# A change to a kernel

A Trainium2 kernel in Tile. Each change is traced through the code before it is run; then its result is given, and at the end why.

## The inputs

From the reference program:

~~~python
kernel_name = 'mk_gnn_ffn_d4_gnn_r8_4c58d2'
~~~

The reference program's inputs, by name, type and shape:

~~~text
x: float32 [6250, 256]
src: int32 [100000]
dst: int32 [100000]
edge_attr_64: float32 [100000, 64]
node_vec1: float32 [6250, 1]
L0_gnn_ln_gamma: float32 [256]
L0_gnn_ln_beta: float32 [256]
L0_gnn_Wq: float32 [256, 256]
L0_gnn_bq: float32 [256]
L0_gnn_Wk: float32 [256, 256]
L0_gnn_bk: float32 [256]
L0_gnn_Wv: float32 [256, 256]
L0_gnn_bv: float32 [256]
L0_gnn_Wskip: float32 [256, 256]
L0_gnn_bskip: float32 [256]
L0_ffn_gamma: float32 [256]
L0_ffn_beta: float32 [256]
L0_ffn_Wr: float32 [256, 8]
L0_ffn_br: float32 [8]
L0_ffn_W1: float32 [8, 256, 512]
L0_ffn_b1: float32 [8, 512]
L0_ffn_W2: float32 [8, 512, 256]
L0_ffn_b2: float32 [8, 256]
L1_gnn_w0: float32 [256, 256]
L1_gnn_w1: float32 [256, 256]
L1_ffn_W_gat: float32 [256, 16]
L1_ffn_att_src: float32 [4, 4]
L1_ffn_att_dst: float32 [4, 4]
L1_ffn_b_gat: float32 [16]
L1_ffn_ln_gamma: float32 [16]
L1_ffn_ln_beta: float32 [16]
L1_ffn_W1: float32 [4, 256, 512]
L1_ffn_b1: float32 [4, 512]
L1_ffn_W2: float32 [4, 512, 256]
L1_ffn_b2: float32 [4, 256]
L1_ffn_edge_index: int32 [2, 131072]
L2_gnn_W_self: float32 [256, 256]
L2_gnn_W_func: float32 [256, 256]
L2_gnn_W_att: float32 [1, 576]
L2_ffn_router_w: float32 [8, 256]
L2_ffn_w1: float32 [8, 256, 256]
L2_ffn_b1: float32 [8, 256]
L2_ffn_w2: float32 [8, 256, 256]
L2_ffn_b2: float32 [8, 256]
L3_gnn_weight: float32 [256, 256]
L3_gnn_attn_l: float32 [4, 64]
L3_gnn_attn_r: float32 [4, 64]
L3_ffn_gate_w: float32 [256, 8]
L3_ffn_gate_b: float32 [8]
L3_ffn_w1: float32 [8, 256, 1024]
L3_ffn_b1: float32 [8, 1024]
L3_ffn_w2: float32 [8, 1024, 256]
L3_ffn_b2: float32 [8, 256]
~~~

## The kernel

This version passes the check below. Parts that the changes do not touch are left out, as marked.

~~~python
import math
from contextlib import ExitStack
import concourse.bass as bass
import concourse.tile as tile
from concourse import mybir
from concourse.bass import ds
# ... lines 7 to 12 stand in the diff
PSUM = bass.MemoryType.PSUM
DRAM = bass.MemoryType.DRAM
N = 6250
D = 256
NT = 49
NP = NT * 128
LAST = N - 128 * (NT - 1)
E0 = 100000
E1 = 131072
CH = 256
# ... lines 23 to 25 left out
FAR = 1 << 20
TOKG = [(g * 4, min(4, NT - g * 4)) for g in range((NT + 3) // 4)]
# ... lines 28 to 30 left out
    return bass.AP(tensor=a.tensor, offset=a.offset + off, ap=[[0, 128], [1, n]])
class Kern:
    def __init__(self, tc, ctx, A, out):
        self.tc, self.nc, self.ctx, self.A, self.out = tc, tc.nc, ctx, A, out
        self.keep = ctx.enter_context(tc.tile_pool(name="keep", bufs=1))
        self.dram = ctx.enter_context(tc.tile_pool(name="dram", bufs=1, space=DRAM))
        self.constants()
    def constants(self):
        nc, keep = self.nc, self.keep
        jp = keep.tile([128, 128], I, name="jp")
        nc.gpsimd.iota(jp, pattern=[[1, 128]], base=0, channel_multiplier=-1)
        self.ident = keep.tile([128, 128], F, name="ident")
        nc.vector.tensor_scalar(self.ident, jp, 0.0, None, op0=ALU.is_equal)
        self.identb = keep.tile([128, 128], BF, name="identb")
        nc.vector.tensor_scalar(self.identb, jp, 0.0, None, op0=ALU.is_equal)
        self.before = keep.tile([128, 128], F, name="before")
        nc.vector.tensor_scalar(self.before, jp, 0.0, None, op0=ALU.is_gt)
        self.ones = keep.tile([128, 128], F, name="ones")
        nc.vector.memset(self.ones, 1.0)
        self.iota = keep.tile([128, 128], F, name="iota")
        nc.gpsimd.iota(self.iota, pattern=[[1, 128]], base=0, channel_multiplier=0,
                       allow_small_or_imprecise_dtypes=True)
        self.iotab = keep.tile([128, 128], BF, name="iotab")
# ... lines 54 to 56 left out
    def load_x(self, pool):
        nc, x = self.nc, self.A["x"]
        X = self.X = pool.tile([128, NT, D], F, name="X")
# ... lines 60 to 65 left out
    def rstd(self, pool, mv, name, n=NT):
# ... lines 67 to 77 left out
        mv = pool.tile([128, NT, 2], F, name=name + "mv")
# ... lines 79 to 81 left out
    def norm_stats2(self, pool, work, name):
        mv, rs = self.norm_stats(pool, work, name)
        mv2 = pool.tile([128, NT, 2], F, name=name + "mv2")
        for t in range(NT):
            xn = work.tile([128, D], F, name="xn")
            self.norm(xn, self.X[:, t, :], mv, rs, t)
            self.stats(work, mv2, t, xn)
        return (mv, rs), (mv2, self.rstd(pool, mv2, name + "rs2"))
# ... lines 90 to 92 left out
    def col(self, pool, a, name, n, eng=None):
        t = pool.tile([128, n], F, name=name)
        with self.nc.allow_non_contiguous_dma(reason="a short vector"):
            (eng or self.nc.sync).dma_start(t, a.rearrange("(k p) -> p k", p=128))
        return t
# ... lines 98 to 106 left out
    def bucket_sort(self, ctx, keep, nm, key, oth, E, clamp=None):
        tc, nc = self.tc, self.nc
        parts = 128 if E % 128 == 0 else 125
        C, NCH = E // parts, n_chunks(E)
        NB = NCH * CH // 128
        sl = keep.tile([128, NB, 2], F, name=nm + "sl")
        cb = keep.tile([1, NCH], I, name=nm + "cb")
        used = keep.tile([1, 1], I, name=nm + "us")
        sld = self.dram.tile([128 * NB, 2], F, name=nm + "sld")
        pool = ctx.enter_context(tc.tile_pool(name=nm + "k", bufs=1, side="right"))
        pl = pool.tile([128, C, 2], F, name="pl")
        hi = pool.tile([128, C], F, name="hi")
        base = pool.tile([128, NT], F, name="base")
# ... lines 120 to 126 left out
            ki = wp.tile([128, C], I, name="ki")
            oi = wp.tile([128, C], I, name="oi")
# ... lines 129 to 149 left out
            ni = wp.tile([128, NT], I, name="ni")
            nc.vector.tensor_scalar(ni, pe[:, 64:64 + NT], float(CH - 1), None, op0=ALU.add)
            nc.vector.tensor_scalar(ni, ni, CH.bit_length() - 1, None, op0=ALU.arith_shift_right)
            nf = wp.tile([128, NT], F, name="nf")
# ... lines 154 to 164 left out
            io = wp.tile([NT, NCH], F, name="io")
# ... lines 166 to 176 left out
        return dict(sl=sl, idx=sl.bitcast(I), cb=cb, used=used, NCH=NCH, nm=nm, C=C, pl=pl, hi=hi,
                    base=base, sld=sld)
    def bucket_place(self, ctx, S):
        tc, nc = self.tc, self.nc
        nm, C, pl, hi, base, sl, sld = (S[k] for k in ("nm", "C", "pl", "hi", "base", "sl", "sld"))
        NB = S["NCH"] * CH // 128
        ri = ctx.enter_context(tc.tile_pool(name=nm + "r", bufs=1, side="right")).tile(
            [128, C], I, name="ri")
        with tc.tile_pool(name=nm + "v", bufs=1, side="right") as wp:
            eq = wp.tile([128, C], F, name="eq")
            pos = wp.tile([128, C], F, name="pos")
            cs = wp.tile([128, C], F, name="cs")
            nc.vector.memset(pos, 0.0)
            one = self.ones[:, 0:1].to_broadcast([128, C])
            for b in range(NT):
                nc.vector.tensor_scalar(eq, hi, float(b), None, op0=ALU.is_equal)
                nc.vector.tensor_tensor_scan(cs, one, eq, base[:, b:b + 1],
                                             op0=ALU.mult, op1=ALU.add)
                yield
                nc.vector.tensor_mul(cs, cs, eq)
                nc.vector.tensor_add(pos, pos, cs)
                yield
            nc.vector.tensor_copy(ri, pos)
            nc.vector.tensor_scalar(cs.bitcast(I), ri, 127, None, op0=ALU.bitwise_and)
            nc.vector.tensor_scalar(pos.bitcast(I), ri, 7, None, op0=ALU.arith_shift_right)
            nc.vector.tensor_copy(eq, cs.bitcast(I))
            nc.vector.tensor_copy(cs, pos.bitcast(I))
            nc.vector.scalar_tensor_tensor(eq, eq, float(NB), cs, op0=ALU.mult, op1=ALU.add)
            nc.vector.tensor_scalar(hi, hi, float(NT), float(FAR), op0=ALU.is_ge, op1=ALU.mult)
            nc.vector.tensor_add(ri, eq, hi)
        for c in range(C):
            s = nc.gpsimd.indirect_dma_start(
                out=sld, out_offset=bass.IndirectOffsetOnAxis(ap=ri[:, c:c + 1], axis=0),
                in_=pl[:, c, :], in_offset=None, bounds_check=128 * NB - 1, oob_is_err=False)
            tc.declare_no_dep(s.ins, group=nm + "sc", reason="each edge has a row of its own")
            tc.add_to_no_dep_group(nm + "sc", s.ins)
            if c % 5 in (1, 4):
# ... lines 214 to 219 stand in the diff
        NCH, P = R + NT - 1, 125
        C = E // P
        sl = keep.tile([128, NCH * 2, 3], F, name=nm + "sl")
        cb = keep.tile([1, NCH], I, name=nm + "cb")
        ed = self.dram.tile([R * CH, 3], I, name=nm + "ed")
        with ExitStack() as cx:
            wp = cx.enter_context(tc.tile_pool(name=nm + "w", bufs=1))
            pl = wp.tile([128, C, 3], I, name="pl")
            ki = wp.tile([P, C], I, name="ki")
            oi = wp.tile([P, C], I, name="oi")
            nc.sync.dma_start(ki, key.rearrange("(p c) -> p c", p=P))
            nc.scalar.dma_start(oi, oth.rearrange("(p c) -> p c", p=P))
            nc.vector.tensor_copy(pl[:P, :, 0], oi)
# ... lines 233 to 250 left out
                bp = pp.tile([128, 512], F, name="bp")
# ... lines 252 to 254 left out
        _, v = nc.values_load_multi_w_load_instructions(
            nbad[0:1, 0:1], min_val=0, max_val=E,
            skip_runtime_bounds_check_because="a count of edges")
# ... lines 258 to 263 left out
        with ExitStack() as cx:
            wp = cx.enter_context(tc.tile_pool(name=nm + "x", bufs=1))
            rp = cx.enter_context(tc.tile_pool(name=nm + "y", bufs=2))
# ... lines 267 to 294 left out
                first = rp.tile([128, 1], F, name="first")
# ... lines 296 to 302 left out
                base = rp.tile([128, 1], F, name="base")
# ... lines 304 to 318 left out
        return dict(sl=sl, idx=sl.bitcast(I), cb=cb, NCH=NCH)
    def radix(self, nm, src, dst, E, K, digit):
        tc, nc = self.tc, self.nc
        P = 125
        C = E // P
# ... lines 324 to 363 left out
    def edge_terms(self, out):
        tc, nc, A = self.tc, self.nc, self.A
        C, n = E0 // 125, 50
        ea = A["edge_attr_64"].rearrange("(p c) j -> p c j", p=125)
        with tc.tile_pool(name="ea", bufs=2) as ep:
# ... lines 369 to 376 left out
    def gather(self, out, table, idx):
        return self.nc.gpsimd.indirect_dma_start(
            out=out, out_offset=None, in_=table,
            in_offset=bass.IndirectOffsetOnAxis(ap=idx, axis=0))
    def buckets(self, S, c, group=8):
# ... lines 382 to 387 left out
    def seg_softmax(self, ctx, S, H, VW, width, table, scores, acc, nm, voff=0, beside=()):
        tc, nc = self.tc, self.nc
        gp = ctx.enter_context(tc.tile_pool(name="gat", bufs=4))
        wp = ctx.enter_context(tc.tile_pool(name="att", bufs=2))
        sp = ctx.enter_context(tc.tile_pool(name="atts", bufs=4))
# ... lines 393 to 397 left out
            row = gp.tile([128, 2, width], F, name="row")
# ... lines 399 to 435 left out
        self.nc.vector.tensor_scalar(mb, self.iota, S["sl"][:, 2 * c + k, 1:2], NEG,
                                     op0=ALU.not_equal, op1=ALU.mult)
# ... lines 438 to 444 left out
    def stage1(self, S, other):
        tc, nc, A = self.tc, self.nc, self.A
# ... lines 447 to 449 left out
        with ExitStack() as big:
# ... lines 451 to 468 left out
                    hT = wp.tile([128, 2, 512], F, name="hT")
# ... lines 470 to 479 left out
                        kp = pp.tile([128, 2, 512], F, name="kp")
# ... lines 481 to 496 left out
            bp = big.enter_context(tc.tile_pool(name="s1", bufs=1, side="right"))
            acc = bp.tile([128, NT, 4, 65], F, name="acc")
            nm = bp.tile([128, NT, 4], F, name="nm")
            nc.gpsimd.memset(acc, 0.0)
            nc.gpsimd.memset(nm, FLOOR)
            with ExitStack() as cx:
# ... lines 503 to 514 left out
                    P = ps.tile([128, 2, 2, 2, 128], F, name="P")
# ... lines 516 to 531 left out
                steps = self.bucket_place(cx, other)
# ... lines 533 to 537 left out
            X = self.load_x(self.ctx.enter_context(tc.tile_pool(name="x", bufs=1)))
            with ExitStack() as cx:
                mp = cx.enter_context(tc.tile_pool(name="s1e", bufs=1))
                wp = cx.enter_context(tc.tile_pool(name="s1ew", bufs=3))
                rl = self.divisor(mp, acc[:, :, :, 64], "rl")
                mv, rs = self.norm_stats(mp, wp, "s1b")
                for t in range(NT):
# ... lines 545 to 547 left out
                    nc.vector.tensor_mul(u, acc[:, t, :, :64],
                                         rl[:, t, :].unsqueeze(2).to_broadcast([128, 4, 64]))
                    uf = u.rearrange("p h c -> p (h c)")
                    nc.vector.tensor_add(uf, uf, sk)
                    xn = wp.tile([128, D], F, name="xn")
# ... lines 553 to 561 stand in the diff
            with ExitStack() as cx:
                mp = cx.enter_context(tc.tile_pool(name="s3st", bufs=1))
                wp = cx.enter_context(tc.tile_pool(name="s3w", bufs=3))
                pp = cx.enter_context(tc.tile_pool(name="s3p", bufs=2, space=PSUM))
                W = self.kxm(mp, "W01", [A["L1_gnn_w0"], A["L1_gnn_w1"]])
                mv, rs = self.norm_stats(mp, wp, "s3")
                for t in range(NT):
                    hT = self.norm_T(wp, pp, mv, rs, t)
# ... lines 570 to 595 stand in the diff
    def norm_T(self, wp, pp, mv, rs, t, xn=None):
        nc = self.nc
        if xn is None:
            xn = wp.tile([128, D], F, name="xn")
        self.norm(xn, self.X[:, t, :], mv, rs, t)
        tps = pp.tile([128, 2, 128], F, name="tps")
        for k in range(2):
            nc.tensor.transpose(tps[:, k, :], xn[:, k * 128:(k + 1) * 128], self.ident)
        hT = wp.tile([128, 2, 128], F, name="hT")
        nc.scalar.activation(hT, tps, AF.Copy)
        return hT
    def norm_cols(self, wp, pp, out, t0, n, norms, affine=None, residual=False,
                  store=None):
        nc, X = self.nc, self.X
        tps = pp.tile([128, 2, 512], F, name="tps4", bufs=1)
        for i in range(n):
            t = t0 + i
            xn = wp.tile([128, D], F, name="xn")
            self.norm(xn, X[:, t, :], *norms[0], t)
            for mr in norms[1:]:
                self.norm(xn, xn, *mr, t)
            for k in range(2):
                nc.tensor.transpose(tps[:, k, i * 128:(i + 1) * 128],
                                    xn[:, k * 128:(k + 1) * 128], self.ident)
            if residual:
                nc.vector.tensor_add(X[:, t, :], X[:, t, :], xn)
            if store is not None:
                nc.sync.dma_start(store[t * 128:(t + 1) * 128, :], xn)
        for k in range(2):
            if affine is None:
                nc.scalar.activation(out[:, k], tps[:, k, :n * 128], AF.Copy)
            else:
                nc.scalar.activation(out[:, k], tps[:, k, :n * 128], AF.Identity,
                                     scale=affine[0][:, k:k + 1], bias=affine[1][:, k:k + 1])
    def logits(self, mp, pp, xT, w, E, bias=None):
        nc = self.nc
        wt = self.kxm(mp, "wg", [w])
        L = mp.tile([128, NT, E], F, name="L")
        lp = pp.tile([128, 512], F, name="lp", bufs=1)
        lv = lp[:, :NT * E].rearrange("p (t e) -> p t e", e=E)
        for t in range(NT):
            for k in range(2):
                nc.tensor.matmul(lv[:, t, :], xT[:, k, t * 128:(t + 1) * 128], wt[:, k, :],
                                 start=(k == 0), stop=(k == 1))
        if bias is None:
            nc.vector.tensor_copy(L, lv)
        else:
            bt = mp.tile([128, E], F, name="bg")
            nc.scalar.dma_start(bt, row_bc(bias, E))
            nc.vector.tensor_add(L, lv, bt.unsqueeze(1).to_broadcast([128, NT, E]))
        return L
# ... lines 647 to 669 left out
    def gates(self, mp, L, E, soft):
        nc = self.nc
        m1, o1 = self.top(mp, L, E, "t1")
        nc.vector.scalar_tensor_tensor(L, o1, NEG, L, op0=ALU.mult, op1=ALU.add)
        m2, o2 = self.top(mp, L, E, "t2")
        s = mp.tile([128, NT], F, name="gsum")
        if soft:
            nc.vector.tensor_sub(m2, m2, m1)
            nc.scalar.activation(m2, m2, AF.Exp)
            nc.vector.memset(m1, 1.0)
        nc.vector.tensor_add(s, m1, m2)
        if not soft:
            nc.vector.tensor_scalar(s, s, 1e-12, None, op0=ALU.max)
        nc.vector.reciprocal(s, s)
# ... lines 684 to 695 stand in the diff
        r = mp.tile([n, 128], F, name="b1r")
        nc.scalar.dma_start(r, b.rearrange("e (k p) -> (e k) p", p=128))
        bp = pp.tile([128, 512], F, name="lp", bufs=1)
        nc.tensor.transpose(bp[:, :n], r, self.ident[:n, :n])
# ... lines 700 to 757 stand in the diff
        at = [bp.tile([128, NT], I, name="at%d" % j) for j in range(2)]
        tok = bp.tile([128, R], I, name="tok")
        eb = bp.tile([1, NS], I, name="eb")
        with ExitStack() as cx:
            mp = cx.enter_context(tc.tile_pool(name="slm", bufs=1))
            wp = cx.enter_context(tc.tile_pool(name="slw", bufs=2))
            pp = cx.enter_context(tc.tile_pool(name="slp", bufs=1, space=PSUM))
            wide = [128, NT, E]
            oh = mp.tile(wide, F, name="ohs")
            nc.vector.tensor_add(oh, ones[0], ones[1])
            ohf = oh.rearrange("p t e -> p (t e)")
            inn = pp.tile([128, 512], F, name="inn")
            nc.tensor.matmul(inn[:, :NT * E], self.before, ohf, start=True, stop=True)
            tot = pp.tile([128, 512], F, name="tots")
            nc.tensor.matmul(tot[:, :NT * E], self.ones, ohf, start=True, stop=True)
            cnt = mp.tile([128, E, NT], F, name="cnts")
# ... lines 774 to 776 left out
            ni = mp.tile([128, E], I, name="nis")
# ... lines 778 to 822 left out
                ol = wp.tile([128, 128, G], BF, name="ol")
                nc.vector.tensor_tensor(ol, io, spread(lane, 128), ALU.is_equal)
                orr = wp.tile([128, 2, R, G], BF, name="orr")
# ... lines 826 to 835 left out
    def routed(self, xd, ones, shares, E, H, W, b2, affine=None):
        tc, nc, X = self.tc, self.nc, self.X
        KH = H // 128
        NS = (2 * NP + E * (CH - 1)) // CH
        O2, O3 = 2 * H, 2 * H + KH * D
        yd = self.dram.tile([NS * CH, D], F, name="yd%d_%d" % (E, H))
        with ExitStack() as big:
            bp = big.enter_context(tc.tile_pool(name="rt", bufs=1))
            at, tok, eb = self.slots2(bp, ones, E, NS)
            with ExitStack() as cx:
# ... lines 846 to 849 left out
                def second(c, hT, w, bb):
                    y = wp.tile([128, 2, D], F, name="yr")
                    for i in range(2):
                        yp = pp.tile([128, D], F, name="yp")
                        for k in range(KH):
                            nc.tensor.matmul(yp, hT[:, k, i * 128:(i + 1) * 128],
                                             w[:, O2 + k * D:O2 + (k + 1) * D],
                                             start=(k == 0), stop=(k == KH - 1))
                        nc.vector.tensor_add(y[:, i], yp, bb)
                    nc.sync.dma_start(yd[c * CH:(c + 1) * CH, :].rearrange("(i p) d -> p i d", p=128), y)
                held = None
                for c in range(NS):
# ... lines 862 to 869 left out
                    bb = ww.tile([128, D], F, name="br")
# ... lines 871 to 881 left out
                    else:
                        for k in range(2):
                            nc.scalar.activation(xe[:, k], tps[:, k], AF.Identity,
                                                 scale=affine[0][:, k:k + 1],
                                                 bias=affine[1][:, k:k + 1])
                    hT = wp.tile([128, KH, CH], F, name="hr")
                    for m in range(KH):
                        hp = pp.tile([128, CH], F, name="hp")
                        for k in range(2):
                            nc.tensor.matmul(hp, w[:, k * H + m * 128:k * H + (m + 1) * 128],
                                             xe[:, k], start=(k == 0), stop=(k == 1))
                        nc.scalar.activation(hT[:, m], hp, AF.Gelu, bias=w[:, O3 + m:O3 + m + 1])
                    if held is not None:
                        second(*held)
                    held = (c, hT, w, bb)
                second(*held)
            with ExitStack() as cx:
                wp = cx.enter_context(tc.tile_pool(name="rtc", bufs=6))
                for t in range(NT):
                    for j in range(2):
                        y = wp.tile([128, D], F, name="yc%d" % j)
# ... lines 903 to 928 stand in the diff
        def scores(c, row, b, wp, sp):
            dd = sp.tile([128, 2 * H], F, name="dd")
            nc.vector.tensor_copy(dd, DD[:, ds(b, 1), :].rearrange("p o h -> p (o h)"))
            s = source(c, row, sp)
            P = ps.tile([128, H, 2, 128], F, name="P")
            mb = [self.mask(sp, S, c, k) for k in range(2)]
            for h0 in range(0, H, nh):
                for k in range(2):
                    nc.tensor.matmul(P[:, h0:h0 + nh, k, :], mb[k],
                                     self.identb.unsqueeze(1).to_broadcast([128, nh, 128]),
# ... lines 939 to 954 left out
    def parts(self, out, r, x):
        nc = self.nc
        nc.scalar.activation(out[0], x, AF.Copy)
        nc.vector.tensor_sub(r, x, out[0])
        nc.scalar.activation(out[1], r, AF.Copy)
        nc.vector.tensor_sub(out[2], r, out[1])
    def edges4(self, cx, S, td, DD, acc, M, EC=48, G=4):
        tc, nc = self.tc, self.nc
        NCH, B = S["NCH"], 2 * G
        kp = cx.enter_context(tc.tile_pool(name="e4k", bufs=1))
        gp = cx.enter_context(tc.tile_pool(name="e4g", bufs=6))
        wp = cx.enter_context(tc.tile_pool(name="e4w", bufs=3))
        sp = cx.enter_context(tc.tile_pool(name="e4s", bufs=4))
        ep_ = cx.enter_context(tc.tile_pool(name="e4e", bufs=2))
        ps = cx.enter_context(tc.tile_pool(name="e4p", bufs=2, space=PSUM))
        pt = cx.enter_context(tc.tile_pool(name="e4t", bufs=1, space=PSUM))
        locb = kp.tile([128, S["NCH"] * 2], BF, name="locb4")
        nc.vector.tensor_copy(locb, S["sl"][:, :, 1])
# ... lines 973 to 975 left out
        nc.gpsimd.iota(kb, pattern=[[0, 1]], base=0, channel_multiplier=1)
# ... lines 977 to 984 left out
        sel = kp.tile([96, B, 128], BF, name="sel4")
# ... lines 986 to 1147 left out
        tc, nc, A = self.tc, self.nc, self.A
# ... lines 1149 to 1168 left out
                    xT = m1.tile([128, 2, NP], F, name="xT")
# ... lines 1170 to 1219 left out
        tc, nc, A, X = self.tc, self.nc, self.A, self.X
# ... lines 1221 to 1258 left out
                    nc.vector.tensor_add(s, row[:, :, D + 1:D + 2], S["sl"][:, 2 * c:2 * c + 2, 2:3])
# ... lines 1260 to 1267 left out
                none = mp.tile([128, NT], F, name="none")
# ... lines 1269 to 1286 left out
        tc, nc, A = self.tc, self.nc, self.A
# ... lines 1288 to 1304 left out
        tc, nc, A, X = self.tc, self.nc, self.A, self.X
# ... lines 1306 to 1325 left out
                xp = pp.tile([128, D], F, name="xp")
# ... lines 1327 to 1352 left out
    def stage8(self):
        tc, nc, A, X = self.tc, self.nc, self.A, self.X
        g = lambda n: A["L3_ffn_" + n]
        E, H = 8, 1024
# ... lines 1357 to 1362 left out
        with ExitStack() as big:
            bp = big.enter_context(tc.tile_pool(name="s8", bufs=1))
# ... lines 1365 to 1434 left out
                def second(e, s0, w, hT, w2, b2):
                    for i in range((w + 127) // 128):
                        n = min(128, w - i * 128)
                        yp = pp.tile([128, D], F, name="yp")
                        for k in range(KH):
                            nc.tensor.matmul(yp[:n], hT[:, k, i * 128:i * 128 + n], w2[:, k, :],
                                             start=(k == 0), stop=(k == KH - 1))
                        y = wp.tile([128, D], F, name="y8", bufs=4)
                        nc.vector.tensor_add(y[:n], yp[:n], b2[:n])
                        r = e * CAP + s0 + i * 128
                        nc.sync.dma_start(yd[r:r + n, :], y[:n])
# ... lines 1446 to 1477 left out
            with ExitStack() as cx:
                mp = cx.enter_context(tc.tile_pool(name="s8e", bufs=1))
                wp = cx.enter_context(tc.tile_pool(name="s8f", bufs=4))
                to = []
# ... lines 1482 to 1485 left out
                for t in range(NT):
# ... lines 1487 to 1489 left out
                    for i in range(3):
# ... lines 1491 to 1496 left out
                        nc.vector.copy_predicated(y, bad, to[i])
                    nc.vector.tensor_add(X[:, t, :], X[:, t, :], y)
    def store_x(self):
# ... lines 1500 to 1502 left out
                              X[:, t:t + 8, :])
        nc.sync.dma_start(self.out[(NT - 1) * 128:N, :], X[:LAST, NT - 1, :])
# ... lines 1505 to 1526 stand in the diff
    import concourse.bacc as bacc
    from concourse.bass_utils import run_bass_kernel_spmd
    nc = bacc.Bacc("TRN2", target_bir_lowering=False, num_devices=1)
    arrays, A = {}, {}
    for name, a in inputs.items():
        if name in UNUSED:
            continue
        a = np.asarray(a)
        if name in TRANSPOSED:
            name, a = name + "_T", a.T
        a = np.ascontiguousarray(a)
# ... lines 1538 to 1544 stand in the diff
        a = np.ascontiguousarray(np.concatenate(
            [cut(w1), cut(w2), b1.reshape(E, H // 128, 128).transpose(0, 2, 1)], axis=2))
        arrays[f"in_{name}_dram"] = a
        A[name] = nc.dram_tensor(f"in_{name}_dram", a.shape, F, kind="ExternalInput").ap()
    out = nc.dram_tensor("out_0_dram", (N, D), F, kind="ExternalOutput").ap()
    with tile.TileContext(nc) as tc, ExitStack() as ctx:
        build(tc, ctx, A, out)
    r = run_bass_kernel_spmd(nc, [arrays], core_ids=[0])
    return r.results[0]["out_0_dram"]
~~~

## The check

Each version is built for the chip and then run in the instruction-level simulator with its race detector on. The run must end, and the outputs must be finite and agree with the reference within bounds. A version can fail by a data race, a semaphore race, a deadlock, NaN or inf, wrong values, a read of memory that it has not written, or a refusal by the build. The simulator fills memory that was never written with NaN and refuses most reads of bytes that still belong to an earlier tile. Tile gives a tile its slot at its first write; tiles of one tag take their slots in the order in which the code first writes them, while other ready work may be reordered; a deadlock over slots is found when the kernel is built. The race detector takes semaphore waits and drains, with what follows from them, as order. Queue order serves between TensorE's matmuls and transposes, except in the row-tile case below; on another engine it does not order a compute instruction's write after an earlier compute instruction's read, whatever the distance. It also counts as data races, when nothing orders them, two engines on one PSUM bank and 32-partition quadrant, reads included; two matmuls from different row tiles of one tiling mode into one bank and quadrant; and two Pool instructions in which different Q7 cores both read or both write the same 16 partitions, the cores being counted from each operand's start partition. A wait on an engine's compute instruction covers its earlier compute instructions. Most reads of SBUF or PSUM bytes last written under another tensor's name are refused, padding included.

## Change 1, to the kernel above

~~~diff
--- before.py
+++ after.py
@@ -7,6 +7,8 @@
 F = mybir.dt.float32
 I = mybir.dt.int32
 BF = mybir.dt.bfloat16
+H16 = mybir.dt.float16
+I16 = mybir.dt.int16
 AF = mybir.ActivationFunctionType
 ALU = mybir.AluOpType
 AX = mybir.AxisListType
@@ -214,6 +216,236 @@
                 yield
         nc.gpsimd.dma_start(sl.rearrange("p b w -> p (b w)"),
                             sld.rearrange("(p b) w -> p (b w)", p=128))
+    def bucket_move(self, cx, keep, nm, key, oth, E, clamp=None, BT=6):
+        tc, nc = self.tc, self.nc
+        P = 128 if E % 128 == 0 else 125
+        C = E // P
+        NG = -(-C // ((128 * 128 - 7 * NT) // P))
+        GC = -(-C // NG)
+        W = (P * GC + 7 * NT + 127) // 128
+        NCH = (E + 7 * NT * NG + NT * (CH - 1)) // CH
+        NB = 2 * NCH
+        groups = [(g, g * GC, min(GC, C - g * GC)) for g in range(NG)]
+        sl = keep.tile([128, NB, 2], F, name=nm + "sl")
+        cb = keep.tile([1, NCH], I, name=nm + "cb")
+        used = keep.tile([1, 1], I, name=nm + "us")
+        sld = self.dram.tile([NB * 16, 8], I, name=nm + "sld")
+        self.made[nm] = dict(sl=sl, idx=sl.bitcast(I), cb=cb, used=used, NCH=NCH)
+        kp = cx.enter_context(tc.tile_pool(name=nm + "k", bufs=1))
+        wp = cx.enter_context(tc.tile_pool(name=nm + "w", bufs=2))
+        pp = cx.enter_context(tc.tile_pool(name=nm + "p", bufs=1, space=PSUM))
+        one = kp.tile([128, 128], H16, name="one16")
+        bef = kp.tile([128, 128], H16, name="bef16")
+        idt = kp.tile([128, 2, 128], H16, name="idt16")
+        nc.vector.memset(one, 1.0)
+        nc.vector.tensor_copy(bef, self.before)
+        nc.vector.tensor_copy(idt[:, 0], self.ident)
+        nc.vector.tensor_scalar(idt[:, 1], self.ident, 128.0, None, op0=ALU.mult)
+        ko = kp.tile([128, 2 * NT - 1], H16, name="ko16")
+        nc.vector.memset(ko, 0.0)
+        nc.vector.memset(ko[:, NT - 1:NT], 1.0)
+        iot = kp.tile([128, 128, BT], H16, name="iot16")
+        nc.vector.tensor_copy(iot, self.iota.unsqueeze(2).to_broadcast([128, 128, BT]))
+        ki = kp.tile([128, C], I, name="ki")
+        oi = kp.tile([128, C], I, name="oi")
+        if P < 128:
+            nc.vector.memset(ki[96:128], NP)
+            nc.vector.memset(oi[96:128], 0)
+        nc.sync.dma_start(ki[:P], key.rearrange("(p c) -> p c", p=P))
+        nc.scalar.dma_start(oi[:P], oth.rearrange("(p c) -> p c", p=P))
+        hi = kp.tile([128, C], H16, name="hi16")
+        v2 = kp.tile([128, 2, C], H16, name="v16")
+        pos = kp.tile([128, C], F, name="pos")
+        posi = pos.bitcast(I)
+        nc.vector.memset(posi, 0)
+        for h in range(0, NB, C):
+            n = min(C, NB - h)
+            nc.sync.dma_start(sld.rearrange("(p b) w -> p (b w)", p=128)[:, h:h + n], posi[:, :n])
+        nc.vector.tensor_scalar(posi, ki, 7, None, op0=ALU.arith_shift_right)
+        nc.vector.tensor_copy(hi, posi)
+        nc.vector.tensor_scalar(ki, ki, 127, None, op0=ALU.bitwise_and)
+        if clamp is None:
+            nc.vector.tensor_scalar(pos, oi, 128.0, 1.0, op0=ALU.mult, op1=ALU.add)
+        else:
+            nc.vector.tensor_scalar(pos, oi, float(clamp), 128.0, op0=ALU.min, op1=ALU.mult)
+            nc.vector.tensor_scalar(pos, pos, 1.0, None, op0=ALU.add)
+        nc.vector.tensor_add(oi, pos, ki)
+        nc.vector.tensor_scalar(ki, oi, 10, None, op0=ALU.arith_shift_right)
+        nc.vector.tensor_copy(v2[:, 0], ki)
+        nc.vector.tensor_scalar(ki, oi, 1023, None, op0=ALU.bitwise_and)
+        nc.vector.tensor_copy(v2[:, 1], ki)
+        yield
+        halves = [(h, min(512, C - h)) for h in range(0, C, 512)]
+        big = pp.tile([128, 2, 512], F, name="big")
+        small = lambda: pp.tile([128, 512], F, name="small")
+        def isb(b):
+            q = wp.tile([128, C], H16, name="isb")
+            nc.vector.tensor_scalar(q, hi, float(b), None, op0=ALU.is_equal)
+            return q
+        for b in range(NT):
+            q = isb(b)
+            for i, (h, n) in enumerate(halves):
+                nc.tensor.matmul(big[:NT, i, :n], ko[:, NT - 1 - b:2 * NT - 1 - b], q[:, h:h + n],
+                                 start=(b == 0), stop=(b == NT - 1))
+            yield
+        cnt = kp.tile([NT, C], F, name="cnt")
+        for i, (h, n) in enumerate(halves):
+            nc.scalar.activation(cnt[:, h:h + n], big[:NT, i, :n], AF.Copy)
+        keepon = oi.bitcast(F)[:NT]
+        nc.vector.memset(keepon, 1.0)
+        for g, c0, n in groups:
+            nc.vector.memset(keepon[:, c0:c0 + 1], 0.0)
+        inc = ki.bitcast(F)[:NT]
+        nc.vector.tensor_tensor_scan(inc, keepon, cnt, 0.0, op0=ALU.mult, op1=ALU.add)
+        n8i = kp.tile([NT, NG], I, name="n8i")
+        for g, c0, n in groups:
+            nc.vector.tensor_scalar(n8i[:, g:g + 1], inc[:, c0 + n - 1:c0 + n], 7.0, None, op0=ALU.add)
+        nc.vector.tensor_scalar(n8i, n8i, 3, None, op0=ALU.arith_shift_right)
+        n8 = kp.tile([NT, NG], F, name="n8")
+        nc.vector.tensor_copy(n8, n8i)
+        yield
+        t = small()
+        nc.tensor.matmul(t[:NT, :NG], self.before[:NT, :NT], n8, start=True, stop=True)
+        l8 = kp.tile([NT, NG], F, name="l8")
+        nc.vector.tensor_copy(l8, t[:NT, :NG])
+        run = kp.tile([NT, NG], F, name="run8")
+        nc.vector.tensor_tensor_scan(run, self.ones[:NT, :NG], n8, 0.0, op0=ALU.mult, op1=ALU.add)
+        ni = kp.tile([NT, 1], I, name="ni")
+        nc.vector.tensor_scalar(ni, run[:, NG - 1:NG], float(CH // 8 - 1), None, op0=ALU.add)
+        nc.vector.tensor_scalar(ni, ni, (CH // 8).bit_length() - 1, None, op0=ALU.arith_shift_right)
+        nf = kp.tile([NT, 1], F, name="nf")
+        nc.vector.tensor_copy(nf, ni)
+        t = small()
+        nc.tensor.matmul(t[:NT, 0:1], self.before[:NT, :NT], nf, start=True, stop=True)
+        nc.tensor.matmul(t[:1, 4:5], nf, self.ones[:NT, 0:1], start=True, stop=True)
+        cbeg = kp.tile([NT, 1], F, name="cbeg")
+        nc.vector.tensor_copy(cbeg, t[:NT, 0:1])
+        nc.vector.tensor_copy(used, t[:1, 4:5])
+        far = kp.tile([NT, NG], F, name="far8")
+        nc.vector.tensor_sub(far, run, n8)
+        nc.vector.tensor_sub(far, far, l8)
+        nc.vector.scalar_tensor_tensor(far, cbeg.to_broadcast([NT, NG]), float(CH // 8), far,
+                                       op0=ALU.mult, op1=ALU.add)
+        yield
+        cend = kp.tile([NT, 1], F, name="cend")
+        nc.vector.tensor_add(cend, cbeg, nf)
+        io = oi.bitcast(F)[:NT, :NCH]
+        nc.gpsimd.iota(io, pattern=[[1, NCH]], base=0, channel_multiplier=0,
+                       allow_small_or_imprecise_dtypes=True)
+        nc.vector.tensor_scalar(io, io, cend, None, op0=ALU.is_ge)
+        for h in range(0, NCH, 512):
+            n = min(512, NCH - h)
+            t = small()
+            nc.tensor.matmul(t[:1, :n], self.ones[:NT, 0:1], io[:, h:h + n], start=True, stop=True)
+            nc.vector.tensor_scalar(cb[:, h:h + n], t[:1, :n], float(NT - 1), None, op0=ALU.min)
+        yield
+        nc.vector.tensor_sub(inc, inc, cnt)
+        for g, c0, n in groups:
+            nc.vector.scalar_tensor_tensor(inc[:, c0:c0 + n], l8[:, g:g + 1].to_broadcast([NT, n]), 8.0,
+                                           inc[:, c0:c0 + n], op0=ALU.mult, op1=ALU.add)
+        ci = cnt.bitcast(I)
+        rl = kp.tile([128, 2, C], H16, name="rl16")
+        first = rl[:NT]
+        nc.vector.tensor_copy(ci, inc)
+        nc.vector.tensor_scalar(oi[:NT], ci, 7, None, op0=ALU.arith_shift_right)
+        nc.vector.tensor_copy(first[:, 1], oi[:NT])
+        nc.vector.tensor_scalar(oi[:NT], ci, 127, None, op0=ALU.bitwise_and)
+        nc.vector.tensor_copy(first[:, 0], oi[:NT])
+        nc.vector.memset(pos, float(1 << 15))
+        yield
+        for b in range(NT):
+            q = isb(b)
+            for i, (h, n) in enumerate(halves):
+                nc.tensor.matmul(big[:, i, :n], bef, q[:, h:h + n], start=True, stop=False)
+                for j in range(2):
+                    nc.tensor.matmul(big[:, i, :n], idt[:NT, j, b:b + 1].to_broadcast([NT, 128]),
+                                     first[:, j, h:h + n], start=False, stop=(j == 1))
+                nc.vector.copy_predicated(pos[:, h:h + n], q.bitcast(I16)[:, h:h + n], big[:, i, :n])
+            yield
+        nc.vector.tensor_copy(ki, pos)
+        nc.vector.tensor_scalar(oi, ki, 7, None, op0=ALU.arith_shift_right)
+        nc.vector.tensor_copy(rl[:, 1], oi)
+        nc.vector.tensor_scalar(oi, ki, 127, None, op0=ALU.bitwise_and)
+        nc.vector.tensor_copy(rl[:, 0], oi)
+        q8 = kp.tile([128, 16], F, name="q8")
+        nc.gpsimd.iota(q8, pattern=[[1, 16]], base=0, channel_multiplier=16,
+                       allow_small_or_imprecise_dtypes=True)
+        yield
+        for g, c0, n in groups:
+            mv = pp.tile([128, 2, W], F, name="mv")
+            for c in range(c0, c0 + n, BT):
+                k = min(BT, c0 + n - c)
+                spread = lambda v, m: v[:, c:c + k].unsqueeze(1).to_broadcast([128, m, k])
+                ol = wp.tile([128, 128, BT], H16, name="ol")
+                nc.vector.tensor_tensor(ol[:, :, :k], iot[:, :, :k], spread(rl[:, 0], 128), ALU.is_equal)
+                orr = wp.tile([128, 3, W, BT], H16, name="orr")
+                nc.vector.tensor_tensor(orr[:, 2, :, :k], iot[:, :W, :k], spread(rl[:, 1], W),
+                                        ALU.is_equal)
+                for j in range(2):
+                    nc.vector.tensor_tensor(orr[:, j, :, :k], orr[:, 2, :, :k], spread(v2[:, j], W),
+                                            ALU.mult)
+                for i in range(k):
+                    nc.tensor.matmul(mv, ol[:, :, i], orr[:, 0:2, :, i], start=(c + i == c0),
+                                     stop=(c + i == c0 + n - 1))
+                yield
+            lo = wp.tile([128, W], F, name="mlo")
+            nc.scalar.activation(lo, mv[:, 1], AF.Copy)
+            nc.vector.scalar_tensor_tensor(lo, mv[:, 0], 1024.0, lo, op0=ALU.mult, op1=ALU.add)
+            t = small()
+            nc.tensor.transpose(t[:W, :128], lo, self.ident)
+            vt = wp.tile([128, 128], I, name="vt")
+            nc.vector.tensor_copy(vt[:W], t[:W, :128])
+            t = small()
+            nc.tensor.matmul(t[:, 0:64], l8[:, g:g + 1].to_broadcast([NT, 128]), self.ident[:NT, :64],
+                             start=True, stop=True)
+            nc.tensor.matmul(t[:, 64:128], far[:, g:g + 1].to_broadcast([NT, 128]),
+                             self.ident[:NT, :64], start=True, stop=True)
+            nc.tensor.matmul(t[:, 128:129], n8[:, g:g + 1].to_broadcast([NT, 128]),
+                             self.ones[:NT, 0:1], start=True, stop=True)
+            tr = wp.tile([128, 129], F, name="tr")
+            nc.scalar.activation(tr, t[:, 0:129], AF.Copy)
+            df = wp.tile([128, NT], F, name="df")
+            nc.vector.tensor_copy(df[:, 0:1], tr[:, 64:65])
+            nc.vector.tensor_sub(df[:, 1:NT], tr[:, 65:64 + NT], tr[:, 64:63 + NT])
+            ge = wp.tile([128, 16, NT], F, name="ge", bufs=1)
+            wide = [128, 16, NT]
+            nc.vector.tensor_tensor(ge, q8.unsqueeze(2).to_broadcast(wide),
+                                    tr[:, 0:NT].unsqueeze(1).to_broadcast(wide), ALU.is_ge)
+            nc.vector.tensor_mul(ge, ge, df.unsqueeze(1).to_broadcast(wide))
+            to = wp.tile([128, 16], F, name="to")
+            nc.vector.tensor_reduce(to, ge, AX.X, ALU.add)
+            nc.vector.tensor_add(to, to, q8)
+            out = wp.tile([128, 16], F, name="outp")
+            nc.vector.tensor_scalar(out, q8, tr[:, 128:129], float(FAR), op0=ALU.is_ge, op1=ALU.mult)
+            ti = wp.tile([128, 16], I, name="ti")
+            nc.vector.tensor_add(ti, to, out)
+            for j in range(16):
+                s = nc.gpsimd.indirect_dma_start(
+                    out=sld, out_offset=bass.IndirectOffsetOnAxis(ap=ti[:W, j:j + 1], axis=0),
+                    in_=vt[:W, 8 * j:8 * j + 8], in_offset=None, bounds_check=NB * 16 - 1,
+                    oob_is_err=False)
+                tc.declare_no_dep(s.ins, group=nm + "sc", reason="each piece has slots of its own")
+                tc.add_to_no_dep_group(nm + "sc", s.ins)
+                if j % 4 == 3:
+                    yield
+        for r0 in range(0, NB, 128):
+            n = min(128, NB - r0)
+            x = wp.tile([128, 128], I, name="xs")
+            nc.sync.dma_start(x[:n], sld[r0 * 16:(r0 + n) * 16, :].rearrange("(r k) w -> r (k w)", k=16))
+            xf = wp.tile([128, 128], F, name="xf")
+            nc.vector.tensor_copy(xf[:n], x[:n])
+            t = small()
+            nc.tensor.transpose(t[:, :n], xf[:n], self.ident[:n, :n])
+            none = wp.tile([128, 128], F, name="none")
+            nc.vector.tensor_scalar(none[:, :n], t[:, :n], 0.0, -256.0, op0=ALU.is_equal, op1=ALU.mult)
+            z = wp.tile([128, 128], I, name="zs")
+            nc.vector.tensor_scalar(z[:, :n], t[:, :n], 1.0, 0.0, op0=ALU.subtract, op1=ALU.max)
+            zz = wp.tile([128, 128], I, name="zz")
+            nc.vector.tensor_scalar(zz[:, :n], z[:, :n], 127, None, op0=ALU.bitwise_and)
+            nc.vector.tensor_add(sl[:, r0:r0 + n, 1], zz[:, :n], none[:, :n])
+            nc.vector.tensor_scalar(sl.bitcast(I)[:, r0:r0 + n, 0], z[:, :n], 7, None,
+                                    op0=ALU.arith_shift_right)
+            yield
     def in_order(self, keep, nm, key, oth, E, extra):
         tc, nc = self.tc, self.nc
         R = (E + CH - 1) // CH
@@ -553,9 +785,9 @@
                     self.norm(xn, X[:, t, :], mv, rs, t)
                     nc.vector.scalar_tensor_tensor(xn, uf, 0.0, xn, op0=ALU.max, op1=ALU.add)
                     nc.vector.tensor_add(X[:, t, :], X[:, t, :], xn)
-    def stage3(self, S):
+    def stage3(self, S, routes):
         tc, nc, A, X = self.tc, self.nc, self.A, self.X
-        wd = self.dram.tile([NP, D], F, name="w1d")
+        wd = self.dram.tile([NP, 3, D], BF, name="w1d")
         with ExitStack() as big:
             bp = big.enter_context(tc.tile_pool(name="s3", bufs=1))
             acc = bp.tile([128, NT, D], F, name="acc3")
@@ -570,26 +802,44 @@
                     wps = pp.tile([128, 512], F, name="wps")
                     for k in range(2):
                         nc.tensor.matmul(wps, hT[:, k, :], W[:, k, :], start=(k == 0), stop=(k == 1))
-                    nc.vector.tensor_copy(acc[:, t, :], wps[:, :D])
-                    o = wp.tile([128, D], F, name="w1o")
-                    nc.scalar.activation(o, wps[:, D:], AF.Copy)
-                    nc.sync.dma_start(wd[t * 128:(t + 1) * 128, :], o)
+                    nc.scalar.activation(acc[:, t, :], wps[:, :D], AF.Copy)
+                    o = wp.tile([128, 3, D], BF, name="w1o")
+                    r = wp.tile([128, D], F, name="w1r")
+                    self.parts([o[:, j] for j in range(3)], r, wps[:, D:])
+                    nc.sync.dma_start(wd[t * 128:(t + 1) * 128], o)
+            wdf = wd.rearrange("n j d -> n (j d)")
             with ExitStack() as cx:
-                gp = cx.enter_context(tc.tile_pool(name="s3g", bufs=8))
-                sp = cx.enter_context(tc.tile_pool(name="s3s", bufs=4))
-                pp = cx.enter_context(tc.tile_pool(name="s3q", bufs=4, space=PSUM))
-                for c in range(S["NCH"]):
+                kp = cx.enter_context(tc.tile_pool(name="s3k", bufs=1))
+                gp = cx.enter_context(tc.tile_pool(name="s3g", bufs=6))
+                sp = cx.enter_context(tc.tile_pool(name="s3s", bufs=2))
+                pp = cx.enter_context(tc.tile_pool(name="s3q", bufs=2, space=PSUM))
+                NCH, G = S["NCH"], 4
+                iog = kp.tile([128, 128, 2 * G], BF, name="iog")
+                nc.vector.tensor_copy(iog, self.iotab.unsqueeze(2).to_broadcast([128, 128, 2 * G]))
+                locb = kp.tile([128, 2 * NCH], BF, name="locb3")
+                nc.vector.tensor_copy(locb, S["sl"][:, :, 1])
+                steps = routes(cx)
+                for c in range(NCH):
+                    next(steps, None)
                     b = self.buckets(S, c)
+                    if c % G == 0:
+                        n = 2 * min(G, NCH - c)
+                        sel = sp.tile([128, 128, 2 * G], BF, name="sel")
+                        nc.vector.tensor_tensor(
+                            sel[:, :, :n], iog[:, :, :n],
+                            locb[:, 2 * c:2 * c + n].unsqueeze(1).to_broadcast([128, 128, n]),
+                            ALU.is_equal)
                     ps = pp.tile([128, D], F, name="nbp")
                     for k in range(2):
-                        row = gp.tile([128, D], F, name="row3")
-                        self.gather(row, wd, S["idx"][:, 2 * c + k, 0:1])
-                        sel = sp.tile([128, 128], F, name="sel")
-                        nc.vector.tensor_scalar(sel, self.iota, S["sl"][:, 2 * c + k, 1:2], None,
-                                                op0=ALU.is_equal)
-                        nc.tensor.matmul(ps, sel, row, start=(k == 0), stop=(k == 1))
+                        row = gp.tile([128, 3 * D], BF, name="row3")
+                        self.gather(row, wdf, S["idx"][:, 2 * c + k, 0:1])
+                        for j in range(3):
+                            nc.tensor.matmul(ps, sel[:, :, 2 * (c % G) + k], row[:, j * D:(j + 1) * D],
+                                             start=(k + j == 0), stop=(k == 1 and j == 2))
                     ab = acc[:, ds(b, 1), :].rearrange("p o d -> p (o d)")
                     nc.vector.tensor_add(ab, ab, ps)
+                for _ in steps:
+                    pass
             for t in range(NT):
                 nc.vector.scalar_tensor_tensor(X[:, t, :], acc[:, t, :], 0.0, X[:, t, :],
                                                op0=ALU.max, op1=ALU.add)
@@ -684,12 +934,6 @@
         nc.vector.tensor_mul(m1, m1, s)
         nc.vector.tensor_mul(m2, m2, s)
         return (o1, o2), (m1, m2)
-    def dense(self, ones, shares, E):
-        nc = self.nc
-        for o, m in zip(ones, shares):
-            nc.vector.tensor_mul(o, o, m.unsqueeze(2).to_broadcast([128, NT, E]))
-        nc.vector.tensor_add(ones[0], ones[0], ones[1])
-        return ones[0]
     def bias_cols(self, mp, pp, b, E, H):
         nc = self.nc
         n = E * H // 128
@@ -700,58 +944,6 @@
         t = mp.tile([128, n], F, name="b1c")
         nc.vector.tensor_copy(t, bp[:, :n])
         return t
-    def experts(self, xT, G, E, H, W1, b1, W2, b2, beside=()):
-        tc, nc, X = self.tc, self.nc, self.X
-        KH = H // 128
-        with ExitStack() as cx:
-            mp = cx.enter_context(tc.tile_pool(name="xm", bufs=1))
-            wp = cx.enter_context(tc.tile_pool(name="xw", bufs=2))
-            pp = cx.enter_context(tc.tile_pool(name="xp", bufs=3, space=PSUM))
-            bc = self.bias_cols(mp, pp, b1, E, H)
-            b2t = mp.tile([E, D], F, name="b2t")
-            nc.scalar.dma_start(b2t, b2)
-            for t0, n in TOKG:
-                gp = pp.tile([128, 512], F, name="lp", bufs=1)
-                for i in range(n):
-                    nc.tensor.transpose(gp[:E, i * 128:(i + 1) * 128], G[:, t0 + i, :], self.ident)
-                gT = wp.tile([E, 512], F, name="gT")
-                nc.scalar.activation(gT[:, :n * 128], gp[:E, :n * 128], AF.Copy)
-                for i in range(n):
-                    yp = pp.tile([128, D], F, name="yp")
-                    nc.tensor.matmul(yp, gT[:, i * 128:(i + 1) * 128], b2t, start=True, stop=True)
-                    nc.vector.tensor_add(X[:, t0 + i, :], X[:, t0 + i, :], yp)
-            def second(e, t0, n, hT, w2):
-                for i in range(n):
-                    yp = pp.tile([128, D], F, name="yp")
-                    for k in range(KH):
-                        nc.tensor.matmul(yp, hT[:, k, i * 128:(i + 1) * 128], w2[:, k, :],
-                                         start=(k == 0), stop=(k == KH - 1))
-                    t = t0 + i
-                    nc.vector.scalar_tensor_tensor(X[:, t, :], yp, G[:, t, e:e + 1], X[:, t, :],
-                                                   op0=ALU.mult, op1=ALU.add)
-            held = None
-            for e in range(E):
-                w1 = wp.tile([128, 2, H], F, name="w1")
-                nc.sync.dma_start(w1, W1[e].rearrange("(k p) h -> p k h", p=128))
-                w2 = wp.tile([128, KH, D], F, name="w2")
-                nc.scalar.dma_start(w2, W2[e].rearrange("(k p) d -> p k d", p=128))
-                for t0, n in TOKG:
-                    w = n * 128
-                    hT = wp.tile([128, KH, 512], F, name="hidT")
-                    for m in range(KH):
-                        hp = pp.tile([128, 512], F, name="hp")
-                        for k in range(2):
-                            nc.tensor.matmul(hp[:, :w], w1[:, k, m * 128:(m + 1) * 128],
-                                             xT[:, k, t0 * 128:t0 * 128 + w],
-                                             start=(k == 0), stop=(k == 1))
-                        nc.scalar.activation(hT[:, m, :w], hp[:, :w], AF.Gelu,
-                                             bias=bc[:, e * KH + m:e * KH + m + 1])
-                    if held is not None:
-                        second(*held)
-                    held = (e, t0, n, hT, w2)
-                    for _ in range(4):
-                        next(iter(beside), None)
-            second(*held)
     def slots2(self, bp, ones, E, NS):
         tc, nc = self.tc, self.nc
         R, G = 2 * NS, 14
@@ -903,26 +1095,25 @@
                         self.gather(y, yd, at[j][:, t:t + 1])
                         nc.vector.scalar_tensor_tensor(X[:, t, :], y, shares[j][:, t:t + 1],
                                                        X[:, t, :], op0=ALU.mult, op1=ALU.add)
-    def stage2(self, routes):
+    def stage2(self):
         tc, nc, A = self.tc, self.nc, self.A
         g = lambda n: A["L0_ffn_" + n]
+        x2 = self.dram.tile([NP, D], F, name="x2d")
         with ExitStack() as big:
             bp = big.enter_context(tc.tile_pool(name="s2", bufs=1))
-            xT = bp.tile([128, 2, NP], F, name="xT")
+            ga, be = self.col(bp, g("gamma"), "ga", 2), self.col(bp, g("beta"), "be", 2)
             with ExitStack() as cx:
+                mp = cx.enter_context(tc.tile_pool(name="s2x", bufs=1))
                 wp = cx.enter_context(tc.tile_pool(name="s2w", bufs=3))
                 pp = cx.enter_context(tc.tile_pool(name="s2p", bufs=2, space=PSUM))
-                ga, be = self.col(bp, g("gamma"), "ga", 2), self.col(bp, g("beta"), "be", 2)
-                norms = self.norm_stats2(bp, wp, "s2")
+                xT = mp.tile([128, 2, NP], F, name="xT")
+                norms = self.norm_stats2(mp, wp, "s2")
                 for t0, n in TOKG:
-                    self.norm_cols(wp, pp, xT[:, :, t0 * 128:(t0 + n) * 128], t0, n, norms, (ga, be))
-                L = self.logits(bp, pp, xT, g("Wr"), 8, g("br"))
-                G = self.dense(*self.gates(bp, L, 8, soft=True), 8)
-            with ExitStack() as cx:
-                steps = self.bucket_place(cx, routes(cx))
-                self.experts(xT, G, 8, 512, g("W1"), g("b1"), g("W2"), g("b2"), beside=steps)
-                for _ in steps:
-                    pass
+                    self.norm_cols(wp, pp, xT[:, :, t0 * 128:(t0 + n) * 128], t0, n, norms, (ga, be),
+                                   store=x2)
+                L = self.logits(mp, pp, xT, g("Wr"), 8, g("br"))
+                picked = self.gates(bp, L, 8, soft=True)
+            self.routed(x2, *picked, 8, 512, A["moe2"], g("b2"), (ga, be))
     def att_scores(self, ps, S, H, slope, DD, source):
         nc = self.nc
         nh = min(H, 2)
@@ -1505,22 +1696,19 @@
 def build(tc, ctx, A, out):
     K = Kern(tc, ctx, A, out)
     by_dst = K.in_order(K.keep, "sa", A["dst"], A["src"], E0, extra=K.edge_terms)
-    ei, made = A["L1_ffn_edge_index"], {}
-    def routes(cx):
-        made["routes"] = K.bucket_sort(cx, K.keep, "sc", ei[1], ei[0], E1, clamp=N - 1)
-        return made["routes"]
+    ei, K.made = A["L1_ffn_edge_index"], {}
     with ExitStack() as cx:
         by_src = K.bucket_sort(cx, K.keep, "sb", A["src"], A["dst"], E0)
         K.stage1(by_dst, by_src)
-    K.stage2(routes)
-    K.stage3(by_src)
-    K.stage4(made["routes"])
+    K.stage2()
+    K.stage3(by_src, lambda cx: K.bucket_move(cx, K.keep, "sc", ei[1], ei[0], E1, clamp=N - 1))
+    K.stage4(K.made["sc"])
     K.stage5(by_dst)
     K.stage6()
     K.stage7()
     K.stage8()
     K.store_x()
-UNUSED = ("node_vec1", "L1_ffn_W1", "L1_ffn_b1", "L1_ffn_W2", "L2_ffn_w1", "L2_ffn_b1", "L2_ffn_w2")
+UNUSED = ("node_vec1", "L0_ffn_W1", "L0_ffn_b1", "L0_ffn_W2", "L1_ffn_W1", "L1_ffn_b1", "L1_ffn_W2", "L2_ffn_w1", "L2_ffn_b1", "L2_ffn_w2")
 TRANSPOSED = ("L2_gnn_W_self", "L2_gnn_W_func", "L2_ffn_router_w")
 def kernel(**inputs):
     import numpy as np
@@ -1538,7 +1726,9 @@
         arrays[f"in_{name}_dram"] = a
         A[name] = nc.dram_tensor(f"in_{name}_dram", a.shape, mybir.dt.from_np(a.dtype),
                                  kind="ExternalInput").ap()
-    for name, p, w in (("moe4", "L1_ffn_", ("W1", "b1", "W2")), ("moe6", "L2_ffn_", ("w1", "b1", "w2"))):
+    for name, p, w in (("moe2", "L0_ffn_", ("W1", "b1", "W2")),
+                       ("moe4", "L1_ffn_", ("W1", "b1", "W2")),
+                       ("moe6", "L2_ffn_", ("w1", "b1", "w2"))):
         w1, b1, w2 = (np.asarray(inputs[p + i]) for i in w)
         E, H = b1.shape
         cut = lambda a: a.reshape(E, -1, 128, a.shape[-1]).transpose(0, 2, 1, 3).reshape(E, 128, -1)
~~~

### Trace

1. The hunks, in order.
- Adds `H16`, `I16`.
- Adds `bucket_move`: pools `sck`, `scw` (bufs 2), PSUM pool `scp` (tags `big`, `small`, `mv`), DRAM `sld`, keep tiles `sl`, `cb`, `used`.
- `stage3` head: `wd` becomes bf16 [NP, 3, D].
- `stage3` body: the `acc` copy moves to ScalarE, `parts` reads `wps[:, D:]`, `s3q` drops to bufs 2, `sel` is batched, and `routes(cx)` is stepped.
- Removes `dense` and `experts`.
- `stage2` stores `x2` and calls `routed` with `moe2`, E 8, H 512.
- `build`, `UNUSED` and the host packing follow.

2. Constants for E1 = 131072. P = 128, C = 1024. (16384 − 343)//128 = 125, so NG = 9 and GC = 114; the last group has c0 = 912, n = 112. W = (14592 + 343 + 127)//128 = 117. NCH = (131072 + 3087 + 12495)//256 = 572, NB = 1144. The `P < 128` branch is skipped.

3. PSUM banks. `big` takes 2, `small` 1, `mv` 936 bytes or 1 bank, `nbp` 2. Six of 8 banks are live in the edge loop. Each `small()` tile is read out before the next call, so one slot cycles without a loop of waits.

4. Zero fill of `sld`. The view `(p b) w -> p (b w)` has b = 18304/128 = 143 and width 143·8 = 1144 = NB. Trips h = 0 (n = 1024) and h = 1024 (n = 120) cover every column from `posi`, zeroed first. The later shift into `posi` is on the same tile, so Tile tracks it after the DMA reads.

5. Packing. The value is oth·128 + 1 + low key, at most 6249·128 + 128 = 800000, exact in fp32. Its high part is at most 781 and its low part 1023, both exact in fp16. `hi` holds key >> 7; the key range is not printed.

6. Counting. Does row b receive bucket b? `ko` is one at column 48; the slice starts at 48 − b, so the one sits at column b. Halves i = 0, 1 are separate banks, each opened by `start=(b == 0)`. `keepon` is zero at each c0, which restarts the scan per group.

7. `n8i` receives count + 7, a whole number, then >> 3. `before[p, j]` is 1 for j > p, so `l8`, `cbeg` are exclusive sums over buckets. The two matmuls into `t[:NT, 0:1]` and `t[:1, 4:5]` each start and stop alone; a start clears bits, not data, so both results survive. `far` = cbeg·32 + run − n8 − l8.

8. Positions. Per b and half, `bef` starts the bank and two matmuls add `first[b, 0]` and 128·`first[b, 1]`. Are those two from another row tile? They have 49 rows from partition 0, which shares array rows with the 128-row matmul before; it is not a different row tile of one tiling mode. `idt[:NT, j, b:b + 1].to_broadcast([NT, 128])` gives out[m, n] = first[b, n], as intended. Positions stay below 14592 + 343 = 14935 ≤ 117·128 = 14976. `copy_predicated` has one PSUM input and SBUF inputs from partition 0; `pos` is set to 32768 before. `rl` is fully overwritten only after the last read of `first`.

9. The move. BT = 6: group 0 runs c = 0 to 108, 19 batches of 6; group 8 ends at c = 1020 with k = 4, and only `[:k]` is read. `mv` takes 234 columns, within one bank, started at `c + i == c0`. Each slot receives one edge at most, so sums are exact. `lo` is read from `mv[:, 1]` by ScalarE and the VectorE read of `mv[:, 0]` depends on `lo`, which orders the two engines on that bank.

10. Piece addresses. Position r·128 + l lands in `vt[r, l]`; piece j of row r is q = 16r + j, matching `q8`. `tr` reads columns 0:129, all written by three single matmuls, the first two through `ident[:NT, :64]`. `df` telescopes `far`: buckets with l8 ≤ q sum to `far` of the last such bucket. An empty bucket shares l8 with its successor, so the successor wins, and trailing empty buckets have l8 = total, which `out` pushes past `bounds_check` by FAR. Row = far + q = cbeg·32 + earlier groups' pieces + local piece, distinct per piece, which supports the no-dependency group. Total chunks ≤ (E + 7·49·9 + 49·255)/256 = NCH.

11. Does the no-dependency group drop the order on `vt` and `ti`? The declaration names only the scatters, all readers of those tiles; the writers are outside the group, as are the zero fill and the `xs` readback.

12. Readback. r0 = 0 to 1024, last n = 120. Chunk c covers `sld` rows 32c to 32c + 31, that is `sl` columns 2c and 2c + 1. An empty slot reads 0, giving index 0 and location −256, which matches no lane. Both lanes of `sl` are written for all 1144 columns. How `stage4` treats padding is left out.

13. `stage3` first part. ScalarE copies `wps[:, :D]`, then `wps[:, D:]`; `tensor_sub(r, x, out[0])` waits on the later ScalarE copy, which covers the earlier one, so the bank is never shared. It has one PSUM input. Three bf16 parts carry 24 mantissa bits. All 49 tiles of `wd` are stored.

14. Edge loop. `sel` column 2(c % 4) + k holds location 2c + k; the tail has n = 2·min(4, NCH − c), and only those columns are read. Six bf16 matmuls accumulate in fp32 into `ps`. Whether the builder raises a precision check on them is left open here. Locations up to 127 are exact in bf16; the padding value of `by_src` is left out.

15. Pool order. The generator opens `sck`, `scw`, `scp` on `cx` after the four `s3` pools and they close in reverse; `for _ in steps` drains it before `K.made["sc"]` is used.

16. SBUF in the edge loop, KiB per partition. X 49, `acc3` 49, `s3k` about 4, `s3g` 9, `s3s` 4. `sck`: `ki`, `oi`, `pos`, `cnt`, `v16`, `rl16` 24, `hi16` 2, small tiles about 4. `scw`: `isb` 4, `ol` 3, `orr` 8.3, `ge` 3.1, the rest about 8. Keep: constants 2.5, `sa` 10.3 plus 1.7, `sb` 7 plus 1.7, `sc` 9 plus 2.3. The total is near 206 by these rounded figures. In bytes: 100352 + 3808 (`iog` 2048, `locb3` 1760) + 9216 + 4096 = 117472; `sck` 26624 + 1024 + 224 + 1536 + 512 = 29920; `scw` 4096 + 3072 + 8448 + 3136 + `mlo` 960 + `vt` 1024 + `tr` 1088 + `df` 448 + 384 + five tags of 1024 = 27776; keep 2304 + 10560 + 1760 + 7040 + 1760 + 9152 + 2304 + 64 (the two `used` tiles) = 34944. Sum 210112 against about 212992, a margin of 3 KiB; further keep tiles in left-out lines are not counted.

17. `stage2`. `norm_cols` stores `xn` before the affine, and `routed` applies `(ga, be)`. `gates` allocates in `bp`, which outlives `routed`; `L` is last used inside `s2x`. NS = (12544 + 2040)//256 = 56, KH = 4. `moe2` has width 1024 + 1024 + 4, matching O2 = 1024, O3 = 2048. The removed `experts` carried only tile-tracked dependencies. The body of `slots2` is mostly left out.

18. Weighing. No printed line gives a certain fault. The open risks are, first, SBUF space with a 3 KiB margin and build checks on the broadcast operands and the fp16 mask view, then the scatter into `sld`. That scatter is the riskiest access; `far` with the FAR push in `out` keeps its rows distinct and in bounds. The forecast is a pass.

Verdict before the run: it passes the check (chance of passing: 62 in 100).

### Result

The version passed the check. It also gave the right result on a Trainium2 chip.

## Why change 1 passed

A near version read memory that it had not written, or went out of bounds:

~~~text
RuntimeError: Attempt to read data for psum tensor small_51142 (id: 2504) accessed memory that's potentially conflicting with
  - yp_46208 (line 1045, 
~~~

From that version to this one:

~~~diff
--- before.py
+++ after.py
@@ -397,8 +397,8 @@
             nc.vector.tensor_copy(vt[:W], t[:W, :128])
             t = small()
-            nc.tensor.matmul(t[:, 0:NT], l8[:, g:g + 1].to_broadcast([NT, 128]), self.ident[:NT, :NT],
+            nc.tensor.matmul(t[:, 0:64], l8[:, g:g + 1].to_broadcast([NT, 128]), self.ident[:NT, :64],
                              start=True, stop=True)
-            nc.tensor.matmul(t[:, 64:64 + NT], far[:, g:g + 1].to_broadcast([NT, 128]),
-                             self.ident[:NT, :NT], start=True, stop=True)
+            nc.tensor.matmul(t[:, 64:128], far[:, g:g + 1].to_broadcast([NT, 128]),
+                             self.ident[:NT, :64], start=True, stop=True)
             nc.tensor.matmul(t[:, 128:129], n8[:, g:g + 1].to_broadcast([NT, 128]),
                              self.ones[:NT, 0:1], start=True, stop=True)
~~~

The most exposed place is `nc.scalar.activation(tr, t[:, 0:129], AF.Copy)`, which reads 129 columns of a fresh `small` tile. The matmuls into `t[:, 0:64]`, `t[:, 64:128]` and `t[:, 128:129]` write all 129 columns on all 128 partitions. In its first 49 rows, `self.ident[:NT, :64]` is zero in columns 49 to 63, so the extra columns receive zeros.

The near version wrote `t[:, 0:NT]` and `t[:, 64:64 + NT]`. With NT = 49, that left columns 49 to 63 and 113 to 127 unwritten, 30 in all. The deciding rule comes from the check and its message: most reads of bytes last written under another tensor's name are refused. The message names `small_51142` against `yp_46208`. The two versions differ only in matmuls into this tile, and this copy is the tile's only reader, so it is the refused read. By the line numbers of the hunks, line 1045 is the `yp` of `routed`, which `stage2` calls before this. The preceding transpose into `t[:W, :128]` covers only 117 partitions, so older bytes likely survived above them.

The Trainium skill, "PSUM — Partial Sum Buffer", states that a starting matmul clears bits, not data, and that bytes it does not write stay readable. The page describes the chip, while the message is the stricter check. Later lines use only columns 0 to 48, 64 to 112 and 128 of `tr`, so the near version was likely harmless on a chip (not run).

The trace in hindsight. Step 10 decided it: "`tr` reads columns 0:129, all written by three single matmuls". Step 18 ranked the scatter into `sld` as the riskiest access and did not name this read.

Step 16 is false in "constants 2.5" and "keep 2304". The seven printed constant tiles take 5·512 + 2·256 = 3072 bytes. The sum becomes 210880 and the margin about 1,900 bytes, not "3 KiB".

The result settles SBUF space, the broadcast operands, the fp16 mask view, the precision check and the padding. Step 16's `sb` and `locb3` sizes rested on the left-out `n_chunks`. Step 11 guessed at the reach of the no-dependency group. Steps 5, 12, 14 and 17 leaned on left-out lines.

To carry over. Where several narrow matmuls fill one PSUM tile and a single copy evacuates a span across them, list the columns and partitions each matmul writes and check that together they cover the whole span read, including gaps that no later line uses.
